# A change to a kernel

A Trainium2 kernel in Tile for eight cores. Each change is traced through the code before it is run; then its result is given, and at the end why.

## The inputs

From the reference program:

~~~python
kernel_name = 'mk_vit_tower_postln_d1_tok_img768_r4_ba472e'
~~~

The reference program's inputs, by name, type and shape, before any split over the cores:

~~~text
x: bfloat16 [16, 3, 112, 112]
L0_tok_W: bfloat16 [192, 768]
L0_tok_b: bfloat16 [192]
L0_attn_Wq: bfloat16 [192, 192]
L0_attn_Wk: bfloat16 [192, 192]
L0_attn_Wv: bfloat16 [192, 192]
L0_attn_Wu: bfloat16 [192, 192]
L0_attn_Wg: bfloat16 [36, 192]
L0_attn_Wo: bfloat16 [192, 192]
L0_attn_prior_mu: bfloat16 [1, 1, 12, 16]
L0_attn_prior_log_tau: bfloat16 [1, 1, 12, 1]
L0_ffn_gate_weight: bfloat16 [16, 192]
L0_ffn_Wg: bfloat16 [16, 768, 192]
L0_ffn_Wu: bfloat16 [16, 768, 192]
L0_ffn_Wd: bfloat16 [16, 192, 768]
L0_ffn_Ws_g: bfloat16 [384, 192]
L0_ffn_Ws_u: bfloat16 [384, 192]
L0_ffn_Ws_d: bfloat16 [192, 384]
~~~

## The kernel

This version passes the check below. Lines that stand in the diff are not repeated here, as marked.

~~~python
import ml_dtypes
import numpy as np
import concourse.bass as bass
from concourse import mybir
# ... lines 5 to 16 stand in the diff
        "L0_ffn_gate_weight": (M8, None),
        "L0_ffn_Wg": (M8, None, None),
        "L0_ffn_Wu": (M8, None, None),
        "L0_ffn_Wd": (M8, None, None),
# ... lines 21 to 97 stand in the diff
        P.dma_start(out=gw_in[:], in_=ins["L0_ffn_gate_weight"][:, :])
        wo_in = sb.tile([96, 2, D], bf, name="wo_in")
        Y.dma_start(out=wo_in[:], in_=ins["L0_attn_Wo"].rearrange("(a p) d -> p a d", p=96))
        eg_in = sb.tile([128, 2, 6, D], bf, name="eg_in")
        eu_in = sb.tile([128, 2, 6, D], bf, name="eu_in")
        ed_in = sb.tile([96, 2, 2, 768], bf, name="ed_in")
        for e in range(2):
            Y.dma_start(out=eg_in[:, e], in_=ins["L0_ffn_Wg"][e].rearrange("(f p) d -> p f d", p=128))
            Y.dma_start(out=eu_in[:, e], in_=ins["L0_ffn_Wu"][e].rearrange("(f p) d -> p f d", p=128))
            Y.dma_start(out=ed_in[:, e], in_=ins["L0_ffn_Wd"][e].rearrange("(a p) f -> p a f", p=96))
        sg_in = sb.tile([128, 3, D], bf, name="sg_in")
        su_in = sb.tile([128, 3, D], bf, name="su_in")
        sd_in = sb.tile([96, 2, 384], bf, name="sd_in")
# ... lines 111 to 333 stand in the diff
        def layernorm(src, dst, nm):
            st = sb.tile([NT, 6], f32, name="st" + nm)
            V.bn_stats(st[:], src)
            mv = sb.tile([NT, 2], f32, name="mv" + nm)
            V.bn_aggr(mv[:], st[:])
            rs = sb.tile([NT, 1], f32, name="rs" + nm)
            S.activation(rs[:], mv[:, 1:2], F.Ln, bias=epst[0:NT])
            S.activation(rs[:], rs[:], F.Exp, scale=-0.5)
# ... lines 342 to 347 stand in the diff
        h1T = sb.tile([96, 2, NT], bf, name="h1T")
        V.tensor_copy(h1T[:], pth[:])
        with tc.collective(replica_groups=groups, shared_outs=[hT_all[:], h_all[:]], sems=2) as cc:
            s1, s2 = cc.sems
            cc.remote_dma_broadcast_einops(hT_all[:], h1T[:], remote_sem=s1, repeat="R p c t -> S p c R t")
# ... lines 353 to 399 stand in the diff
            V.tensor_copy(xeT[:, e], px2[:])
        def cp(i, o, n):
            (V.tensor_copy if i % 2 == 0 else S.copy)(o, n)
        egT = sb.tile([96, 2, 2, 768], bf, name="egT")
        euT = sb.tile([96, 2, 2, 768], bf, name="euT")
        edT = sb.tile([128, 2, 6, D], bf, name="edT")
        n = 0
        for e in range(2):
            for (src, dst) in ((eg_in, egT), (eu_in, euT)):
                for a in range(2):
                    pt = fl.tile([96, 768], bf, name="pt", tag="fl")
                    for f in range(6):
                        T.transpose(pt[:, f * 128:(f + 1) * 128], src[:, e, f, a * 96:(a + 1) * 96], identb)
                    cp(n, dst[:, e, a], pt[:]); n += 1
            for q in range(2):
                pt = fl.tile([128, 3, D], bf, name="pt", tag="fl")
                for f in range(3):
                    for a in range(2):
                        T.transpose(pt[:, f, a * 96:(a + 1) * 96], ed_in[:, e, a, (q * 3 + f) * 128:(q * 3 + f + 1) * 128], identb[0:96, 0:96])
                cp(n, edT[:, e, q * 3:q * 3 + 3], pt[:]); n += 1
        sgT = sb.tile([96, 2, 384], bf, name="sgT")
        suT = sb.tile([96, 2, 384], bf, name="suT")
        sdT = sb.tile([128, 3, D], bf, name="sdT")
        for (src, dst) in ((sg_in, sgT), (su_in, suT)):
            pt = fl.tile([96, 2, 384], bf, name="pt", tag="fl")
            for a in range(2):
                for f in range(3):
                    T.transpose(pt[:, a, f * 128:(f + 1) * 128], src[:, f, a * 96:(a + 1) * 96], identb)
            cp(n, dst[:], pt[:]); n += 1
        pt = fl.tile([128, 3, D], bf, name="pt", tag="fl")
        for f in range(3):
            for a in range(2):
                T.transpose(pt[:, f, a * 96:(a + 1) * 96], sd_in[:, a, f * 128:(f + 1) * 128], identb[0:96, 0:96])
        cp(n, sdT[:], pt[:]); n += 1
        def silu_mul(dst, pgt, put):
# ... lines 435 to 441 stand in the diff
                T.matmul(pls[:], xeT[:, e, a], gwb[:, a, e, 0:1], start=(a == 0), stop=(a == 1))
            sc = sb.tile([NT, 1], f32, name=f"sc{e}")
            S.activation(sc[:], pls[:], F.Tanh, scale=0.5)
            V.tensor_scalar(sc[:], sc[:], 1.0, 0.5, A.add, A.mult)
            act = sb.tile([128, 6, NT], bf, name=f"act{e}")
            for q in range(2):
                pgt = pb.tile([128, 3, NT], f32, name="pgt", tag="big")
                put = pb.tile([128, 3, NT], f32, name="put", tag="big")
                for f in range(3):
                    fs = slice((q * 3 + f) * 128, (q * 3 + f + 1) * 128)
                    for a in range(2):
                        T.matmul(pgt[:, f], egT[:, e, a, fs], xeT[:, e, a], start=(a == 0), stop=(a == 1))
                for f in range(3):
                    fs = slice((q * 3 + f) * 128, (q * 3 + f + 1) * 128)
# ... lines 456 to 477 stand in the diff
        for f in range(3):
            for a in range(2):
                T.matmul(pgt[:, f], sgT[:, a, f * 128:(f + 1) * 128], h1T[:, a], start=(a == 0), stop=(a == 1))
        for f in range(3):
# ... lines 482 to 496 stand in the diff
                                           repeat="R (a b) f -> S (R a) b f", sizes={"a": 14, "b": 7})
            cc.wait_inc(s1, 16, acquire=[o_all[:]])
        Y.dma_start(out=outs[0].rearrange("n l d -> (n l d)").rearrange("(p f) -> p f", p=112), in_=o_all[:])
~~~

## The check

Each version is built for the chip and then run in the instruction-level simulator with its race detector on. The run must end, and the outputs must be finite and agree with the reference within bounds. A version can fail by a data race, a semaphore race, a deadlock, NaN or inf, wrong values, a read of memory that it has not written, or a refusal by the build. The simulator fills memory that was never written with NaN and refuses most reads of bytes that still belong to an earlier tile. Tile gives a tile its slot at its first write; tiles of one tag take their slots in the order in which the code first writes them, while other ready work may be reordered; a deadlock over slots is found when the kernel is built.

## Change 1, to the kernel above

~~~diff
--- before.py
+++ after.py
@@ -5,12 +5,13 @@
 from concourse.mybir import AluOpType as A, ActivationFunctionType as F, AxisListType as AX
 M8 = ("core_a", "core_b", "hbm")
 NT = 98
+MT = 113
 H = 12
 D = 192
 TP = 112
 NC = 7
-ACT_CH = (1, 3, 5)
-NACT = len(ACT_CH)
+NA = NC * TP
+ACT_CH = (0, 2, 4, 6)
 def input_shard_spec():
     return {
         "x": (M8, None, None, None),
@@ -21,77 +22,116 @@
     }
 def _tables():
     L, dh = 49, 16
-    t = np.arange(NT) % L
-    img = np.arange(NT) // L
-    same = img[:, None] == img[None, :]
+    row = np.arange(MT)
+    img = (row >= 64).astype(int)
+    t = row - 64 * img
+    valid = t < L
+    t = np.where(valid, t, 0)
+    same = (img[:, None] == img[None, :]) & valid[:, None] & valid[None, :]
     causal = (same & (t[:, None] <= t[None, :])).astype(np.float64)
+    causal[~valid, ~valid] = 1.0
     block = same.astype(np.float64) / L
-    n = (t + 1).astype(np.float64)
-    dmat = block - causal / n[None, :]
-    cen = np.eye(NT) - block
+    n = np.where(valid, t + 1, 1).astype(np.float64)
+    dmat = block - np.where(same, causal, 0.0) / n[None, :]
+    cen = np.where(same, np.eye(MT), 0.0) - block
     inv = 1.0 / 10000.0 ** (np.arange(0, dh, 2, dtype=np.float32) / np.float32(dh))
     ang = np.arange(L, dtype=np.float32)[:, None] * inv[None, :].astype(np.float32)
     cos = np.repeat(np.cos(ang), 2, axis=-1)[t]
     sin = np.repeat(np.sin(ang), 2, axis=-1)[t]
     sgn = np.concatenate([-np.ones(8), np.ones(8)])
     sin = sin * sgn[None, :]
-    cols = {}
-    parts = []
+    cols, parts = {}, []
     off = 0
     def add(name, a):
         nonlocal off
         a = np.asarray(a, dtype=np.float32)
-        full = np.zeros((128, a.shape[1]), np.float32)
+        full = np.zeros((MT, a.shape[1]), np.float32)
         full[: a.shape[0]] = a
         cols[name] = (off, off + a.shape[1])
         off += a.shape[1]
         parts.append(full)
-    add("ident", np.eye(NT))
+    add("ident", np.eye(MT))
     add("causal", causal)
     add("dmat", dmat)
     add("cen", cen)
-    add("cos", cos)
-    add("sin", sin)
     add("n", n[:, None])
     add("rn", (1.0 / n)[:, None])
     add("nepsrn", (-1e-12 / n)[:, None])
-    tab = np.concatenate(parts, axis=1)[:NT]
-    bt = np.zeros((128, 128 + NT + 2 * D), np.float32)
-    bt[:, :128] = np.eye(128)
-    bt[:NT, 128:128 + NT] = causal
+    kap = np.array([0.5 if q in ACT_CH else 1.0 for q in range(NC)])
+    w = TP * (NC - np.arange(NC))
+    cst = kap * (w - 1) + 0.5 * TP * np.array([sum(1 for r in ACT_CH if r < q) for q in range(NC)])
+    add("nkap", np.tile(-kap, (MT, 1)))
+    cr = np.zeros((MT, NC))
+    cr[0] = cst
+    add("cst", cr)
+    on = np.zeros((MT, TP))
+    on[0] = 1.0
+    add("one", on)
+    tab = np.concatenate(parts, axis=1)
+    bt = np.zeros((128, MT + 2 * D + 96 + 32), np.float32)
+    bt[:MT, 0:MT] = causal
     for c in range(2):
-        bt[:96, 128 + NT + c * D + c * 96:128 + NT + c * D + c * 96 + 96] = np.eye(96)
-    return np.ascontiguousarray(tab), cols, bt.astype(ml_dtypes.bfloat16)
+        bt[:96, MT + c * D + c * 96:MT + c * D + c * 96 + 96] = np.eye(96)
+    hb = np.arange(96) // 16
+    bt[:96, MT + 2 * D:MT + 2 * D + 96] = np.eye(96) - (hb[:, None] == hb[None, :]) / 16.0
+    bt[:MT, MT + 2 * D + 96:MT + 2 * D + 112] = cos
+    bt[:MT, MT + 2 * D + 112:] = sin
+    b16 = ml_dtypes.bfloat16
+    return np.ascontiguousarray(tab), cols, bt.astype(b16), np.eye(128, dtype=np.float32).astype(b16)
 def kernel(tc, ins, outs):
     nc = tc.nc
     bf, f32, i32 = mybir.dt.bfloat16, mybir.dt.float32, mybir.dt.int32
     V, S, P, T, Y = nc.vector, nc.scalar, nc.gpsimd, nc.tensor, nc.sync
-    tab_np, cols, bt_np = _tables()
+    tab_np, cols, bt_np, id_np = _tables()
     tab_d = nc.inline_tensor(tab_np, name="tab")
     bt_d = nc.inline_tensor(bt_np, name="bt")
+    id_d = nc.inline_tensor(id_np, name="idn")
     groups = [list(range(8))]
-    W_TAB = tab_np.shape[1]
     with tc.sbuf_pool(name="sb", bufs=1) as sb, tc.sbuf_pool(name="rot", bufs=2) as rot, \
             tc.psum_pool(name="pw", bufs=1) as pw, tc.psum_pool(name="fl", bufs=1) as fl, tc.psum_pool(name="pm", bufs=2) as pm, \
             tc.psum_pool(name="pb", bufs=4) as pb:
-        S.preload_act_table_set("natural_log_exp_and_others")
         xs = sb.tile([42, 1792], bf, name="xs")
         Y.dma_start(out=xs[:], in_=ins["x"].rearrange("n c (i pi) w -> (n c i) (pi w)", pi=16))
+        idt = sb.tile([128, 128], bf, name="idt")
+        S.dma_start(out=idt[:], in_=id_d[:])
         wt_in = sb.tile([96, 2, 768], bf, name="wt_in")
         S.dma_start(out=wt_in[:], in_=ins["L0_tok_W"].rearrange("(a p) k -> p a k", p=96))
-        bt = sb.tile([128, 128 + NT + 2 * D], bf, name="bt")
-        Y.dma_start(out=bt[:], in_=bt_d[:])
-        wq_in = sb.tile([96, 4, 2, D], bf, name="wq_in")
-        for i, nm in enumerate(["Wu", "Wq", "Wk", "Wv"]):
-            (S, Y, Y, Y)[i].dma_start(out=wq_in[:, i], in_=ins["L0_attn_" + nm].rearrange("(a p) d -> p a d", p=96))
+        S.preload_act_table_set("natural_log_exp_and_others")
         bcol = sb.tile([96, 2], bf, name="bcol")
         P.dma_start(out=bcol[:], in_=ins["L0_tok_b"].rearrange("(a p) -> p a", p=96))
-        lt = sb.tile([NT, H], bf, name="lt")
-        P.dma_start(out=lt[:], in_=ins["L0_attn_prior_log_tau"].rearrange("a b h d -> (a b) (h d)").to_broadcast([NT, H]))
-        mu = sb.tile([NT, D], bf, name="mu")
-        P.dma_start(out=mu[:], in_=ins["L0_attn_prior_mu"].rearrange("a b h d -> (a b) (h d)").to_broadcast([NT, D]))
-        tab = sb.tile([NT, W_TAB], f32, name="tab")
-        P.dma_start(out=tab[:], in_=tab_d[:])
+        wq_in = sb.tile([96, 4, 2, D], bf, name="wq_in")
+        def wload(i, nm):
+            Y.dma_start(out=wq_in[:, i], in_=ins["L0_attn_" + nm].rearrange("(a p) d -> p a d", p=96))
+        wload(0, "Wu")
+        bt = sb.tile([128, bt_np.shape[1]], bf, name="bt")
+        Y.dma_start(out=bt[:], in_=bt_d[:])
+        wload(1, "Wq")
+        wload(2, "Wk")
+        tab = sb.tile([MT, tab_np.shape[1]], f32, name="tab")
+        Y.dma_start(out=tab[:], in_=tab_d[:])
+        wload(3, "Wv")
+        def tb(name, p=MT):
+            a, b = cols[name]
+            return tab[0:p, a:b]
+        identf = tb("ident")
+        identb = idt[:]
+        causb = bt[0:MT, 0:MT]
+        idp = bt[0:96, MT:MT + 2 * D].rearrange("p (c d) -> p c d", c=2)
+        cenw = bt[0:96, MT + 2 * D:MT + 2 * D + 96]
+        cosb = bt[0:MT, MT + 2 * D + 96:MT + 2 * D + 112]
+        sinb = bt[0:MT, MT + 2 * D + 112:MT + 2 * D + 128]
+        xr = sb.tile([42, 7, 256], bf, name="xr")
+        xrv = xr[:].rearrange("p j (pi pj) -> p j pi pj", pi=16)
+        xsv = xs[:].rearrange("p (pi j pj) -> p j pi pj", pi=16, j=7)
+        V.tensor_copy(xrv[:, 0:4], xsv[:, 0:4])
+        S.copy(xrv[:, 4:6], xsv[:, 4:6])
+        P.tensor_copy(xrv[:, 6:7], xsv[:, 6:7])
+        hT = sb.tile([96, 2, 128], bf, name="hT")
+        P.memset(hT[:], 0.0)
+        lt = sb.tile([MT, H], bf, name="lt")
+        P.dma_start(out=lt[:], in_=ins["L0_attn_prior_log_tau"].rearrange("a b h d -> (a b) (h d)").to_broadcast([MT, H]))
+        mu = sb.tile([MT, D], bf, name="mu")
+        P.dma_start(out=mu[:], in_=ins["L0_attn_prior_mu"].rearrange("a b h d -> (a b) (h d)").to_broadcast([MT, D]))
         wg_in = sb.tile([36, D], bf, name="wg_in")
         P.dma_start(out=wg_in[:], in_=ins["L0_attn_Wg"][:, :])
         gw_in = sb.tile([2, D], bf, name="gw_in")
@@ -111,223 +151,230 @@
         Y.dma_start(out=sg_in[:], in_=ins["L0_ffn_Ws_g"].rearrange("(f p) d -> p f d", p=128))
         Y.dma_start(out=su_in[:], in_=ins["L0_ffn_Ws_u"].rearrange("(f p) d -> p f d", p=128))
         Y.dma_start(out=sd_in[:], in_=ins["L0_ffn_Ws_d"].rearrange("(a p) f -> p a f", p=96))
-        def tb(name, p=NT):
-            a, b = cols[name]
-            return tab[0:p, a:b]
-        identf = tb("ident")
-        identb = bt[:, 0:128]
-        causb = bt[0:NT, 128:128 + NT]
-        idp = bt[0:96, 128 + NT:].rearrange("p (c d) -> p c d", c=2)
-        xr = sb.tile([42, 7, 256], bf, name="xr")
-        xrv = xr[:].rearrange("p j (pi pj) -> p j pi pj", pi=16)
-        xsv = xs[:].rearrange("p (pi j pj) -> p j pi pj", pi=16, j=7)
-        V.tensor_copy(xrv[:, 0:3], xsv[:, 0:3])
-        S.copy(xrv[:, 3:5], xsv[:, 3:5])
-        P.tensor_copy(xrv[:, 5:7], xsv[:, 5:7])
-        cfp = sb.tile([NT, 2, H, 32], bf, name="cfp")
+        qkp = sb.tile([MT, 24, 32], bf, name="qkp")
+        P.memset(qkp[:], 0.0)
+        cfp = sb.tile([MT, 2, H, 32], bf, name="cfp")
         P.memset(cfp[:], 0.0)
-        qkp = sb.tile([NT, 24, 32], bf, name="qkp")
-        P.memset(qkp[:], 0.0)
         epst = sb.tile([128, 1], f32, name="epst")
         P.memset(epst[:], 1e-5)
-        lnb = sb.tile([NT, 1], f32, name="lnb")
+        lnb = sb.tile([MT, 1], f32, name="lnb")
         P.memset(lnb[:], float(10.0 * np.log(2.0)))
-        ones = sb.tile([TP, NT], bf, name="ones")
-        half = sb.tile([TP, NT], bf, name="half")
-        P.memset(ones[:], 1.0)
-        P.memset(half[:], 0.5)
-        corrb = sb.tile([1, TP, NC], bf, name="corrb")
-        P.memset(corrb[:], 0.0)
-        for r in ACT_CH:
-            P.memset(corrb[:, :, r], -0.5)
-        corrf = corrb[:].rearrange("o a b -> o (a b)")
-        slot_i = sb.tile([128, 1], i32, name="slot_i")
-        P.iota(slot_i[:], pattern=[[0, 1]], base=0, channel_multiplier=1)
-        slot = sb.tile([128, 1], f32, name="slot")
-        P.tensor_scalar(slot[:], slot_i[:], 0.5 * TP * NACT, None, A.subtract)
-        idx = sb.tile([TP, 8 * NT], i32, name="idx")
-        P.iota(idx[:], pattern=[[1, 8 * NT]], base=0, channel_multiplier=0)
+        am = sb.tile([MT, H, 64], bf, name="am")
+        P.memset(am[:], 0.0)
+        onec = sb.tile([TP, 2], bf, name="onec")
+        P.memset(onec[:, 0:1], 1.0)
+        P.memset(onec[:, 1:2], 0.5)
+        slot_i = sb.tile([TP, NT], i32, name="slot_i")
+        P.iota(slot_i[:], pattern=[[1, NT]], base=0, channel_multiplier=0)
+        slot = sb.tile([TP, NT], bf, name="slot")
+        P.tensor_copy(slot[:], slot_i[:])
+        idx = sb.tile([TP, NC, TP], i32, name="idx")
+        P.iota(idx[:], pattern=[[-1, NC], [-NC, TP]], base=1023, channel_multiplier=0)
         hT_all = sb.tile([96, 2, 8, NT], bf, name="hT_all")
         h_all = sb.tile([TP, NC, D], bf, name="h_all")
-        Yr = sb.tile([NT, 8, D], bf, name="Yr")
+        STr = [sb.tile([NT, 8, NT], bf, name=f"STr{e}") for e in range(2)]
+        oer = [sb.tile([NT, 8, D], bf, name=f"oer{e}") for e in range(2)]
         o_all = sb.tile([112, 7 * D], bf, name="o_all")
         wT = sb.tile([128, 6, D], bf, name="wT")
+        xT = sb.tile([128, 2, 7, 42], bf, name="xT")
         for g in range(2):
             pt = pb.tile([128, 3, D], bf, name="pt", tag="big")
             for c in range(3):
                 for a in range(2):
                     T.transpose(pt[:, c, a * 96:(a + 1) * 96], wt_in[:, a, g * 384:(g + 1) * 384][:, c::3], identb[0:96, 0:96])
             (V.tensor_copy if g == 0 else S.copy)(wT[:, g * 3:(g + 1) * 3], pt[:])
-        xT = sb.tile([128, 2, 7, 42], bf, name="xT")
         for g in range(2):
             pt = pb.tile([128, 7, 42], bf, name="ptx", tag="big")
             for j in range(7):
                 T.transpose(pt[:, j], xr[:, j, g * 128:(g + 1) * 128], identb[0:42, 0:42])
             (V.tensor_copy if g == 0 else S.copy)(xT[:, g], pt[:])
         xTv = xT[:].rearrange("p g j (n c i) -> p g c n i j", n=2, c=3)
-        hT = sb.tile([96, 2, NT], bf, name="hT")
+        hTc = sb.tile([96, 2, NT], bf, name="hTc")
         hTl = sb.tile([96, 2, NT], bf, name="hTl")
         hTf = sb.tile([96, 2, NT], f32, name="hTf")
         ph_ = pm.tile([96, 2, NT], f32, name="ph_", tag="sm")
         for a in range(2):
             for m in range(6):
                 T.matmul(ph_[:, a], wT[:, m, a * 96:(a + 1) * 96], xTv[:, m // 3, m % 3], start=(m == 0), stop=(m == 5))
+        hTp = hT[:].rearrange("p a (n t) -> p (a n) t", n=2)[:, :, 0:49]
         bb = bcol[:].unsqueeze(2).to_broadcast([96, 2, NT])
-        V.tensor_tensor(hT[:], ph_[:], bb, A.add)
-        V.tensor_tensor(hTf[:], ph_[:], bb, A.add)
-        P.tensor_tensor(hTl[:], hTf[:], hT[:], A.subtract)
-        aT = sb.tile([96, 2, 804], bf, name="aT")
-        for i in range(4):
+        V.tensor_tensor(hT[:].rearrange("p a (n t) -> p a n t", n=2)[:, :, :, 0:49], ph_[:].rearrange("p a (n t) -> p a n t", n=2),
+                        bcol[:].unsqueeze(2).unsqueeze(3).to_broadcast([96, 2, 2, 49]), A.add)
+        aT = sb.tile([96, 2, 612], bf, name="aT")
+        vT = sb.tile([96, 2, D], bf, name="vT")
+        for i in range(3):
             pt = pw.tile([96, 2, D], bf, name="pt", tag="wt")
             for a in range(2):
                 for b in range(2):
                     T.transpose(pt[:, b, a * 96:(a + 1) * 96], wq_in[:, i, a, b * 96:(b + 1) * 96], identb[0:96, 0:96])
-            (V.tensor_copy if i % 2 == 0 else S.copy)(aT[:, :, i * D:(i + 1) * D], pt[:])
+            (S.copy if i % 2 == 0 else V.tensor_copy)(aT[:, :, i * D:(i + 1) * D], pt[:])
+        pt = pw.tile([96, 2, D], f32, name="ptv", tag="wt")
+        for a in range(2):
+            for b in range(2):
+                T.matmul(pt[:, b, a * 96:(a + 1) * 96], wq_in[:, 3, a, b * 96:(b + 1) * 96], cenw, start=True, stop=True)
+        S.copy(vT[:], pt[:])
         pt = pw.tile([96, 2, 36], bf, name="pt", tag="wt")
         for b in range(2):
             T.transpose(pt[:, b], wg_in[:, b * 96:(b + 1) * 96], identb[0:36, 0:36])
-        V.tensor_copy(aT[:, :, 768:804], pt[:])
-        tau = sb.tile([NT, H], f32, name="tau")
+        S.copy(aT[:, :, 576:612], pt[:])
+        def proj(ps, w, c0, c1):
+            for a in range(2):
+                T.matmul(ps, hT[:, a, 0:MT], w[:, a, c0:c1], start=(a == 0), stop=(a == 1))
+        pu = pm.tile([MT, D], f32, name="pu", tag="sm")
+        proj(pu[:], aT, 0, 192)
+        u = sb.tile([MT, D], bf, name="u")
+        V.tensor_copy(u[:], pu[:])
+        V.tensor_tensor(hTf[:], ph_[:], bb, A.add)
+        P.tensor_copy(hTc[:], hTf[:])
+        P.tensor_tensor(hTl[:], hTf[:], hTc[:], A.subtract)
+        tau = sb.tile([MT, H], f32, name="tau")
         V.tensor_scalar(tau[:], lt[:], -50.0, 30.0, A.max, A.min)
         S.activation(tau[:], tau[:], F.Exp)
-        rden = sb.tile([NT, H], f32, name="rden")
+        taumu = sb.tile([MT, D], bf, name="taumu")
+        V.tensor_tensor(taumu[:].rearrange("p (h d) -> p h d", h=H), mu[:].rearrange("p (h d) -> p h d", h=H),
+                        tau[:].unsqueeze(2).to_broadcast([MT, H, 16]), A.mult)
+        pus = pm.tile([MT, D], f32, name="pus", tag="sm")
+        T.matmul(pus[:], causb, u[:], start=True, stop=False)
+        T.matmul(pus[:], identb[0:MT, 0:MT], taumu[:], start=False, stop=True)
+        pqk = pb.tile([MT, 24, 16], f32, name="pqk", tag="big")
+        proj(pqk[:].rearrange("p a b -> p (a b)"), aT, 192, 576)
+        qkb = sb.tile([MT, 24, 16], bf, name="qkb")
+        S.copy(qkb[:], pqk[:])
+        pvg = pb.tile([MT, 228], f32, name="pvg", tag="big")
+        proj(pvg[:, 0:36], aT, 576, 612)
+        proj(pvg[:, 36:228], vT, 0, 192)
+        prod = sb.tile([MT, H, 16], f32, name="prod")
+        V.tensor_tensor(prod[:].rearrange("p a b -> p (a b)"), pus[:], u[:], A.mult)
+        sraw = sb.tile([MT, H], f32, name="sraw")
+        V.tensor_reduce(sraw[:], prod[:], AX.X, A.add)
+        rden = sb.tile([MT, H], f32, name="rden")
         V.tensor_scalar(rden[:], tau[:], tb("n"), -4.0, A.add, A.mult)
         V.reciprocal(rden[:], rden[:])
-        taumu = sb.tile([NT, D], bf, name="taumu")
-        V.tensor_tensor(taumu[:].rearrange("p (h d) -> p h d", h=H), mu[:].rearrange("p (h d) -> p h d", h=H),
-                        tau[:].unsqueeze(2).to_broadcast([NT, H, 16]), A.mult)
-        def proj(ps, c0, c1):
-            for a in range(2):
-                T.matmul(ps, hT[:, a], aT[:, a, c0:c1], start=(a == 0), stop=(a == 1))
-        pu = pm.tile([NT, D], f32, name="pu", tag="sm")
-        proj(pu[:], 0, 192)
-        u = sb.tile([NT, D], bf, name="u")
-        V.tensor_copy(u[:], pu[:])
-        pus = pm.tile([NT, D], f32, name="pus", tag="sm")
-        T.matmul(pus[:], identb[0:NT, 0:NT], taumu[:], start=True, stop=False)
-        T.matmul(pus[:], causb, u[:], start=False, stop=True)
-        pqk = pb.tile([NT, 24, 16], f32, name="pqk", tag="big")
-        proj(pqk[:].rearrange("p a b -> p (a b)"), 192, 576)
-        pvg = pb.tile([NT, 228], f32, name="pvg", tag="big")
-        proj(pvg[:], 576, 804)
-        prod = sb.tile([NT, H, 16], f32, name="prod")
-        V.tensor_tensor(prod[:].rearrange("p a b -> p (a b)"), pus[:], u[:], A.mult)
-        sraw = sb.tile([NT, H], f32, name="sraw")
-        V.tensor_reduce(sraw[:], prod[:], AX.X, A.add)
-        ep = sb.tile([NT, 2, H], f32, name="ep")
+        ep = sb.tile([MT, 2, H], f32, name="ep")
         V.tensor_tensor(ep[:, 1], sraw[:], rden[:], A.mult)
-        psT = pm.tile([H, NT], f32, name="psT", tag="sm")
-        T.transpose(psT[:], ep[:, 1], identf[0:NT, 0:NT])
+        psT = pm.tile([H, MT], f32, name="psT", tag="sm")
+        T.transpose(psT[:], ep[:, 1], identf)
         mx = sb.tile([H, 2], f32, name="mx")
-        V.tensor_reduce(mx[:], psT[:].rearrange("h (n l) -> h n l", n=2), AX.X, A.max, negate=True)
-        pe = pm.tile([NT, H], f32, name="pe", tag="sm")
-        T.matmul(pe[:], identf[0:NT, 0:NT], ep[:, 1], start=True, stop=False)
-        mxb = sb.tile([H, 2, 49], f32, name="mxb")
-        V.tensor_copy(mxb[:], mx[:].unsqueeze(2).to_broadcast([H, 2, 49]))
-        T.matmul(pe[:], mxb[:].rearrange("h n l -> h (n l)"), identf[0:H, 0:H], start=False, stop=True)
+        V.tensor_reduce(mx[:, 0:1], psT[:, 0:49], AX.X, A.max, negate=True)
+        V.tensor_reduce(mx[:, 1:2], psT[:, 64:113], AX.X, A.max, negate=True)
+        pe = pm.tile([MT, H], f32, name="pe", tag="sm")
+        T.matmul(pe[:], identf, ep[:, 1], start=True, stop=False)
+        mxb = sb.tile([H, 2, 64], f32, name="mxb")
+        V.tensor_copy(mxb[:], mx[:].unsqueeze(2).to_broadcast([H, 2, 64]))
+        T.matmul(pe[:], mxb[:].rearrange("h n l -> h (n l)")[:, 0:MT], identf[0:H, 0:H], start=False, stop=True)
         S.activation(ep[:, 0], pe[:], F.Exp)
-        qk = sb.tile([NT, 24, 16], f32, name="qk")
-        t2 = sb.tile([NT, 24, 16], f32, name="t2")
-        cosb = tb("cos").unsqueeze(1).to_broadcast([NT, 24, 16])
-        sinv = tb("sin")
-        V.tensor_tensor(qk[:], pqk[:], cosb, A.mult)
-        V.tensor_tensor(t2[:, :, 0:8], pqk[:, :, 8:16], sinv[:, 0:8].unsqueeze(1).to_broadcast([NT, 24, 8]), A.mult)
-        V.tensor_tensor(t2[:, :, 8:16], pqk[:, :, 0:8], sinv[:, 8:16].unsqueeze(1).to_broadcast([NT, 24, 8]), A.mult)
+        qk = sb.tile([MT, 24, 16], bf, name="qk")
+        t2 = sb.tile([MT, 24, 16], bf, name="t2")
+        V.tensor_tensor(t2[:, :, 0:8], qkb[:, :, 8:16], sinb[:, 0:8].unsqueeze(1).to_broadcast([MT, 24, 8]), A.mult)
+        V.tensor_tensor(t2[:, :, 8:16], qkb[:, :, 0:8], sinb[:, 8:16].unsqueeze(1).to_broadcast([MT, 24, 8]), A.mult)
+        V.tensor_tensor(qk[:], qkb[:], cosb.unsqueeze(1).to_broadcast([MT, 24, 16]), A.mult)
         V.tensor_tensor(qkp[:, :, 0:16], qk[:], t2[:], A.add)
-        sq = sb.tile([NT, 24, 16], f32, name="sq")
+        sq = sb.tile([MT, 24, 16], f32, name="sq")
         S.activation(sq[:], qkp[:, :, 0:16], F.Square)
-        ss = sb.tile([NT, 24], f32, name="ss")
+        ss = sb.tile([MT, 24], f32, name="ss")
         V.tensor_reduce(ss[:], sq[:], AX.X, A.add)
         V.tensor_scalar(ss[:], ss[:], 1e-24, float(2.0 ** 20), A.max, A.mult)
-        nrm = sb.tile([NT, 24], f32, name="nrm")
+        nrm = sb.tile([MT, 24], f32, name="nrm")
         S.activation(nrm[:], ss[:], F.Ln)
         S.activation(nrm[:], nrm[:], F.Exp, scale=-0.5, bias=lnb[:])
-        eg = sb.tile([NT, H, 2], f32, name="eg")
-        S.activation(eg[:], pvg[:, 192:228].rearrange("p (h g) -> p h g", g=3)[:, :, 0:2], F.Exp, scale=-1.0)
-        V.tensor_scalar(eg[:], eg[:], 1.0, None, A.add)
-        sig = sb.tile([NT, H, 2], f32, name="sig")
+        eg = sb.tile([MT, H, 2], f32, name="eg")
+        S.activation(eg[:], pvg[:, 0:36].rearrange("p (h g) -> p h g", g=3)[:, :, 0:2], F.Exp, scale=-1.0)
+        P.tensor_scalar(eg[:], eg[:], 1.0, None, A.add)
+        vc = sb.tile([MT, H, 16], bf, name="vc")
+        S.copy(vc[:].rearrange("p h d -> p (h d)"), pvg[:, 36:228])
+        sig = sb.tile([MT, H, 2], f32, name="sig")
         V.reciprocal(sig[:], eg[:])
-        bet = sb.tile([NT, H], f32, name="bet")
-        V.tensor_tensor(bet[:], sig[:, :, 0], sig[:, :, 1], A.subtract)
-        V.scalar_tensor_tensor(bet[:], bet[:], tb("rn"), nrm[:, 0:H], A.mult, A.mult)
-        shn = sb.tile([NT, H], f32, name="shn")
-        V.tensor_tensor(shn[:], sig[:, :, 1], nrm[:, 0:H], A.mult)
-        V.tensor_copy(cfp[:, 0, :, 1], bet[:])
-        V.tensor_copy(cfp[:, 1, :, 2], nrm[:, H:24])
-        vm = sb.tile([NT, H], f32, name="vm")
-        V.tensor_reduce(vm[:], pvg[:, 0:192].rearrange("p (h d) -> p h d", h=H), AX.X, A.add)
-        vc = sb.tile([NT, H, 16], bf, name="vc")
-        V.scalar_tensor_tensor(vc[:], vm[:].unsqueeze(2).to_broadcast([NT, H, 16]), -1.0 / 16.0,
-                               pvg[:, 0:192].rearrange("p (h d) -> p h d", h=H), A.mult, A.add)
-        ptq = pw.tile([128, 6, NT], bf, name="ptq", tag="wt")
+        bet0 = sb.tile([MT, H], f32, name="bet0")
+        P.tensor_tensor(bet0[:], sig[:, :, 0], sig[:, :, 1], A.subtract)
+        ptq = pw.tile([128, 6, 128], bf, name="ptq", tag="wt")
         for g in range(6):
-            T.transpose(ptq[:, g], qkp[:, g * 4:(g + 1) * 4].rearrange("p a b -> p (a b)"), identb[0:NT, 0:NT])
-        qkT = sb.tile([128, 6, NT], bf, name="qkT")
-        V.tensor_copy(qkT[:], ptq[:])
-        qkm = sb.tile([NT, 4, 3, NT], bf, name="qkm")
-        for b in range(4):
-            pq = pb.tile([NT, 3, NT], f32, name="pq", tag="big")
-            for g in range(3):
-                T.matmul(pq[:, g], qkT[32 * b:32 * b + 32, 3 + g], qkT[32 * b:32 * b + 32, g], start=True, stop=True)
-            V.tensor_tensor(qkm[:, b], pq[:], causb.unsqueeze(1).to_broadcast([NT, 3, NT]), A.mult)
-        pst = pm.tile([NT, 60], f32, name="pst", tag="sm")
+            T.transpose(ptq[:, g, 0:MT], qkp[:, g * 4:(g + 1) * 4].rearrange("p a b -> p (a b)"), identb[0:MT, 0:MT])
+        qkT = sb.tile([128, 6, MT], bf, name="qkT")
+        V.tensor_copy(qkT[:, 0:3], ptq[:, 0:3, 0:MT])
+        S.copy(qkT[:, 3:6], ptq[:, 3:6, 0:MT])
+        qkm = sb.tile([MT, H, 49], bf, name="qkm")
+        cau = sb.tile([MT, 49], bf, name="cau")
+        P.tensor_copy(cau[0:64], causb[0:64, 0:49])
+        P.tensor_copy(cau[64:MT], causb[64:MT, 64:MT])
+        bet = sb.tile([MT, H], f32, name="bet")
+        V.scalar_tensor_tensor(bet[:], bet0[:], tb("rn"), nrm[:, 0:H], A.mult, A.mult)
+        shn = sb.tile([MT, H], f32, name="shn")
+        P.tensor_tensor(shn[:], sig[:, :, 1], nrm[:, 0:H], A.mult)
+        P.tensor_copy(cfp[:, 0, :, 1], bet[:])
+        P.tensor_copy(cfp[:, 1, :, 2], nrm[:, H:24])
+        def scores(src, half):
+            pq = pb.tile([MT, 6, 49], f32, name="pq", tag="big")
+            for i in range(6):
+                h = half * 6 + i
+                g, b = h // 4, h % 4
+                for n, (lo, hi) in enumerate(((0, 64), (64, MT))):
+                    T.matmul(pq[lo:hi, i], src[32 * b:32 * b + 32, 3 + g, lo:hi], src[32 * b:32 * b + 32, g, 64 * n:64 * n + 49],
+                             start=True, stop=True)
+            return pq
+        for half in range(2):
+            pq = scores(qkT, half)
+            V.tensor_tensor(qkm[:, half * 6:half * 6 + 6], pq[:], cau[:].unsqueeze(1).to_broadcast([MT, 6, 49]), A.mult)
+        pst = pm.tile([MT, 60], f32, name="pst", tag="sm")
         ep2 = ep[:].rearrange("p a h -> p (a h)")
         T.matmul(pst[:, 0:12], tb("causal"), ep[:, 0], start=True, stop=True)
         T.matmul(pst[:, 12:36], tb("dmat"), ep2, start=True, stop=True)
         T.matmul(pst[:, 36:60], tb("cen"), ep2, start=True, stop=True)
-        ra = sb.tile([NT, H], f32, name="ra")
+        ra = sb.tile([MT, H], f32, name="ra")
         V.tensor_scalar(ra[:], pst[:, 0:12], 1e-12, None, A.add)
         V.reciprocal(ra[:], ra[:])
-        al = sb.tile([NT, H], f32, name="al")
+        al = sb.tile([MT, H], f32, name="al")
         V.tensor_tensor(al[:], ra[:], shn[:], A.mult)
-        g1 = sb.tile([NT, H], f32, name="g1")
+        g1 = sb.tile([MT, H], f32, name="g1")
         V.scalar_tensor_tensor(g1[:], pst[:, 12:24], tb("nepsrn"), al[:], A.add, A.mult)
-        g2 = sb.tile([NT, H], f32, name="g2")
+        g2 = sb.tile([MT, H], f32, name="g2")
         V.tensor_tensor(g2[:], pst[:, 24:36], bet[:], A.mult)
         V.tensor_tensor(cfp[:, 0, :, 2], g1[:], g2[:], A.add)
-        V.tensor_copy(cfp[:, 0, :, 0], al[:])
+        P.tensor_copy(cfp[:, 0, :, 0], al[:])
         V.tensor_tensor(cfp[:, 1, :, 0:2], pst[:, 36:60].rearrange("p (a h) -> p h a", a=2),
-                        nrm[:, H:24].unsqueeze(2).to_broadcast([NT, H, 2]), A.mult)
-        ptc = pw.tile([128, 6, NT], bf, name="ptc", tag="wt")
+                        nrm[:, H:24].unsqueeze(2).to_broadcast([MT, H, 2]), A.mult)
+        ptc = pw.tile([128, 6, 128], bf, name="ptc", tag="wt")
         for g in range(6):
-            T.transpose(ptc[:, g], cfp[:, g // 3, (g % 3) * 4:(g % 3) * 4 + 4].rearrange("p a b -> p (a b)"), identb[0:NT, 0:NT])
-        cT = sb.tile([128, 6, NT], bf, name="cT")
-        V.tensor_copy(cT[:, 0:3], ptc[:, 0:3])
-        S.copy(cT[:, 3:6], ptc[:, 3:6])
-        am = sb.tile([NT, 4, 3, NT], bf, name="am")
-        for b in range(4):
-            pq = pb.tile([NT, 3, NT], f32, name="pq", tag="big")
-            for g in range(3):
-                T.matmul(pq[:, g], cT[32 * b:32 * b + 32, 3 + g], cT[32 * b:32 * b + 32, g], start=True, stop=True)
-            V.tensor_tensor(am[:, b], pq[:], qkm[:, b], A.mult)
-        po = pm.tile([NT, H, 16], f32, name="po", tag="sm")
-        for b in range(4):
-            for g in range(3):
-                h = g * 4 + b
-                T.matmul(po[:, h], am[:, b, g], vc[:, h], start=True, stop=True)
-        osq = sb.tile([NT, H, 16], f32, name="osq")
+            T.transpose(ptc[:, g, 0:MT], cfp[:, g // 3, (g % 3) * 4:(g % 3) * 4 + 4].rearrange("p a b -> p (a b)"), identb[0:MT, 0:MT])
+        cT = sb.tile([128, 6, MT], bf, name="cT")
+        V.tensor_copy(cT[:, 0:3], ptc[:, 0:3, 0:MT])
+        S.copy(cT[:, 3:6], ptc[:, 3:6, 0:MT])
+        for half in range(2):
+            pq = scores(cT, half)
+            V.tensor_tensor(am[:, half * 6:half * 6 + 6, 0:49], pq[:], qkm[:, half * 6:half * 6 + 6], A.mult)
+        po = pm.tile([MT, H, 16], f32, name="po", tag="sm")
+        for h in range(H):
+            T.matmul(po[0:64, h], am[0:49, h, 0:64], vc[0:49, h], start=True, stop=True)
+            T.matmul(po[64:MT, h], am[64:MT, h, 0:49], vc[64:MT, h], start=True, stop=True)
+        osq = sb.tile([MT, H, 16], f32, name="osq")
         S.activation(osq[:], po[:], F.Square)
-        ovar = sb.tile([NT, H], f32, name="ovar")
+        ovar = sb.tile([MT, H], f32, name="ovar")
         V.tensor_reduce(ovar[:], osq[:], AX.X, A.add)
-        S.activation(ovar[:], ovar[:], F.Ln, scale=1.0 / 16.0, bias=epst[0:NT])
+        S.activation(ovar[:], ovar[:], F.Ln, scale=1.0 / 16.0, bias=epst[0:MT])
         S.activation(ovar[:], ovar[:], F.Exp, scale=-0.5)
-        on = sb.tile([NT, H, 16], bf, name="on")
-        V.tensor_tensor(on[:], po[:], ovar[:].unsqueeze(2).to_broadcast([NT, H, 16]), A.mult)
+        on = sb.tile([MT, H, 16], bf, name="on")
+        V.tensor_tensor(on[:], po[:], ovar[:].unsqueeze(2).to_broadcast([MT, H, 16]), A.mult)
         woT = sb.tile([96, 2, D], bf, name="woT")
         pt = pw.tile([96, 2, D], bf, name="pt", tag="wt")
         for a in range(2):
             for b in range(2):
                 T.transpose(pt[:, b, a * 96:(a + 1) * 96], wo_in[:, a, b * 96:(b + 1) * 96], identb[0:96, 0:96])
         S.copy(woT[:], pt[:])
-        pto = pw.tile([96, 2, NT], bf, name="pto", tag="wt")
+        pg = pw.tile([96, 2, 2], bf, name="pg", tag="wt")
+        for a in range(2):
+            T.transpose(pg[:, a], gw_in[:, a * 96:(a + 1) * 96], identb[0:2, 0:2])
+        gwc = sb.tile([96, 2, 2], bf, name="gwc")
+        S.copy(gwc[:], pg[:])
+        gwb = sb.tile([96, 2, 2, TP], bf, name="gwb")
+        P.tensor_copy(gwb[:], gwc[:].unsqueeze(3).to_broadcast([96, 2, 2, TP]))
+        pto = pw.tile([96, 2, 128], bf, name="pto", tag="wt")
         onf = on[:].rearrange("p a b -> p (a b)")
         for a in range(2):
-            T.transpose(pto[:, a], onf[:, a * 96:(a + 1) * 96], identb[0:NT, 0:NT])
+            T.transpose(pto[:, a, 0:MT], onf[:, a * 96:(a + 1) * 96], identb[0:MT, 0:MT])
         oT = sb.tile([96, 2, NT], bf, name="oT")
-        V.tensor_copy(oT[:], pto[:])
+        V.tensor_copy(oT[:].rearrange("p a (n t) -> p a n t", n=2), pto[:].rearrange("p a (n t) -> p a n t", n=2)[:, :, :, 0:49])
         px = pm.tile([NT, D], f32, name="px", tag="sm")
         for a in range(2):
-            T.matmul(px[:], hT[:, a], idp[:, a], start=(a == 0), stop=False)
+            T.matmul(px[:], hTc[:, a], idp[:, a], start=(a == 0), stop=False)
             T.matmul(px[:], hTl[:, a], idp[:, a], start=False, stop=False)
         for a in range(2):
             T.matmul(px[:], oT[:, a], woT[:, a], start=False, stop=(a == 1))
@@ -342,6 +389,7 @@
             V.tensor_scalar(dst, src, mv[:, 0:1], rs[:], A.subtract, A.mult)
         h1 = sb.tile([NT, D], bf, name="h1")
         layernorm(px[:], h1[:], "a")
+        S.preload_act_table_set("silu_and_others")
         pth = pw.tile([96, 2, NT], bf, name="pth", tag="wt")
         for a in range(2):
             T.transpose(pth[:, a], h1[:, a * 96:(a + 1) * 96], identb[0:NT, 0:NT])
@@ -353,47 +401,47 @@
             cc.remote_dma_broadcast_einops(h_all[:], h1[:], remote_sem=s2, repeat="R (a b) f -> S (R a) b f", sizes={"a": 14, "b": 7})
             cc.wait_inc(s1, 16, acquire=[hT_all[:]])
             cc.wait_inc(s2, 16, acquire=[h_all[:]])
-        pg = pw.tile([96, 2, 2], bf, name="pg", tag="wt")
-        for a in range(2):
-            T.transpose(pg[:, a], gw_in[:, a * 96:(a + 1) * 96], identb[0:2, 0:2])
-        gwb = sb.tile([96, 2, 2, TP], bf, name="gwb")
-        V.tensor_copy(gwb[:], pg[:].unsqueeze(3).to_broadcast([96, 2, 2, TP]))
-        Lk = sb.tile([TP, 2, 8 * NT], i32, name="Lk")
-        pLc = pm.tile([TP, 16], f32, name="pLc", tag="sm")
-        Lc = sb.tile([TP, 2, 8], f32, name="Lc")
-        ST = sb.tile([NT, 2, 8 * NT], bf, name="ST")
+        Lk = sb.tile([TP, 2, NA], i32, name="Lk")
+        Lc = sb.tile([TP, 2, NC], f32, name="Lc")
+        acc = sb.tile([TP, 2, NC], f32, name="acc")
+        rank = sb.tile([TP, 2, NC], f32, name="rank")
         Sm = sb.tile([TP, 2, NC, NT], bf, name="Sm")
         xeT = sb.tile([96, 2, 2, NT], bf, name="xeT")
+        hv = [hT_all[:, a].rearrange("p r t -> p (r t)").rearrange("p (r b) -> p b r", b=NC) for a in range(2)]
+        halves = ((0, 4), (4, 7))
         for e in range(2):
             Lf = Lk[:, e].bitcast(f32)
-            for hf in range(2):
-                pl = pb.tile([TP, 4 * NT], f32, name="pl", tag="big")
+            pLc = pm.tile([TP, 8], f32, name="pLc", tag="sm")
+            for (b0, b1) in halves:
+                pl = pb.tile([TP, (b1 - b0) * TP], f32, name="pl", tag="big")
                 for a in range(2):
-                    T.matmul(pl[:], gwb[:, a, e], hT_all[:, a, 4 * hf:4 * hf + 4], start=(a == 0), stop=(a == 1))
-                cs = slice(hf * 4 * NT, (hf + 1) * 4 * NT)
-                V.scalar_tensor_tensor(Lk[:, e, cs], pl[:].bitcast(i32), -1024, idx[:, cs], A.bitwise_and, A.bitwise_or)
+                    T.matmul(pl[:], gwb[:, a, e], hv[a][:, b0:b1], start=(a == 0), stop=(a == 1))
+                cs = slice(b0 * TP, b1 * TP)
+                V.scalar_tensor_tensor(Lk[:, e, cs], pl[:].bitcast(i32), -1024, idx[:, b0:b1].rearrange("p b r -> p (b r)"),
+                                       A.bitwise_and, A.bitwise_or)
+                for r in range(b0, b1):
+                    T.transpose(pLc[:, r:r + 1], Lf[0:1, r * TP:(r + 1) * TP], identf[0:1, 0:1])
+            V.tensor_copy(Lc[:, e], pLc[:, 0:NC])
+            pc = pm.tile([TP, 8], f32, name="pc", tag="sm")
+            G = []
             for r in range(NC):
-                T.transpose(pLc[:, e * 8 + r:e * 8 + r + 1], Lf[0:1, r::NC], identf[0:1, 0:1])
-            V.tensor_copy(Lc[:, e, 0:NC], pLc[:, e * 8:e * 8 + NC])
-            pr = [pb.tile([NT, 4 * NT], f32, name="pr", tag="big") for _ in range(2)]
-            for hf in range(2):
-                T.matmul(pr[hf][:], ones[0:1, :], corrf[:, hf * 4 * NT:(hf + 1) * 4 * NT], start=True, stop=False)
+                w = NA - r * TP
+                g = rot.tile([TP, w], bf, name=f"G{r}")
+                G.append(g)
+                if r in ACT_CH:
+                    S.activation(g[:], Lf[:, r * TP:], F.Sign, scale=-1.0, bias=Lc[:, e, r:r + 1], accum_out=acc[:, e, r:r + 1])
+                else:
+                    V.tensor_scalar(g[:], Lf[:, r * TP:], Lc[:, e, r:r + 1], 0.0, A.is_lt, A.add, accum_out=acc[:, e, r:r + 1])
+                T.matmul(pc[:, r:r + 1], tb("one", 1), tb("cst", 1)[:, r:r + 1], start=True, stop=(r == 0))
+                for q in range(r):
+                    k = 1 if q in ACT_CH else 0
+                    T.matmul(pc[:, r:r + 1], G[q][:, (r - q) * TP:(r - q + 1) * TP], onec[:, k:k + 1], start=False, stop=(q == r - 1))
+            tmp = sb.tile([TP, NC], f32, name=f"tmp{e}")
+            V.tensor_tensor(tmp[:], acc[:, e], tb("nkap", TP), A.mult)
+            V.tensor_tensor(rank[:, e], tmp[:], pc[:, 0:NC], A.add)
+            px2 = pm.tile([96, 2, NT], f32, name="px2", tag="sm")
             for r in range(NC):
-                G = rot.tile([TP, 8 * NT], bf, name="G", bufs=4)
-                if r in ACT_CH:
-                    S.activation(G[:], Lf, F.Sign, scale=-1.0, bias=Lc[:, e, r:r + 1])
-                else:
-                    V.tensor_scalar(G[:], Lf, Lc[:, e, r:r + 1], None, A.is_lt)
-                for hf in range(2):
-                    T.matmul(pr[hf][:], (half if r in ACT_CH else ones)[:], G[:, hf * 4 * NT:(hf + 1) * 4 * NT],
-                             start=False, stop=(r == NC - 1))
-            for hf in range(2):
-                V.tensor_scalar(ST[:, e, hf * 4 * NT:(hf + 1) * 4 * NT], pr[hf][:], slot[0:NT], None, A.is_equal)
-            pS = pw.tile([TP, NC, NT], bf, name="pS", tag="wt")
-            for r in range(NC):
-                T.transpose(pS[:, r], ST[:, e, r::NC], identb[0:NT, 0:NT])
-            (S.copy if e == 0 else V.tensor_copy)(Sm[:, e], pS[:])
-            px2 = pm.tile([96, 2, NT], f32, name="px2", tag="sm")
+                V.tensor_scalar(Sm[:, e, r], slot[:], rank[:, e, r:r + 1], None, A.is_equal)
             for a in range(2):
                 for r in range(NC):
                     T.matmul(px2[:, a], h_all[:, r, a * 96:(a + 1) * 96], Sm[:, e, r], start=(r == 0), stop=(r == NC - 1))
@@ -435,7 +483,8 @@
             sgt = rot.tile([128, 3, NT], bf, name="sgt")
             S.activation(sgt[:], pgt, F.Silu)
             V.tensor_tensor(dst, put, sgt[:], A.mult)
-        oe = sb.tile([NT, 2, D], bf, name="oe")
+        oe = [sb.tile([NT, D], bf, name=f"oe{e}") for e in range(2)]
+        ST = [sb.tile([NT, 8, NT], bf, name=f"ST{e}") for e in range(2)]
         for e in range(2):
             pls = pm.tile([NT, 1], f32, name="pls", tag="sm")
             for a in range(2):
@@ -456,22 +505,20 @@
                     for a in range(2):
                         T.matmul(put[:, f], euT[:, e, a, fs], xeT[:, e, a], start=(a == 0), stop=(a == 1))
                 silu_mul(act[:, q * 3:q * 3 + 3], pgt[:], put[:])
+            pS = pw.tile([NT, NC, TP], bf, name="pS", tag="wt")
+            for r in range(NC):
+                T.transpose(pS[:, r], Sm[:, e, r], identb[0:TP, 0:TP])
+            S.copy(ST[e][:].rearrange("p s t -> p (s t)").rearrange("p (r b) -> p b r", b=NC), pS[:])
             pd = pm.tile([NT, D], f32, name="pd", tag="sm")
             for f in range(6):
                 T.matmul(pd[:], act[:, f], edT[:, e, f], start=(f == 0), stop=(f == 5))
-            V.tensor_scalar(oe[:, e], pd[:], sc[:], None, A.mult)
-        Yl = sb.tile([NT, 8, D], bf, name="Yl")
-        for r2 in range(4):
-            py = pb.tile([NT, 2, D], f32, name="py", tag="big")
-            for r in range(2):
-                rr = r2 * 2 + r
-                for e in range(2):
-                    T.matmul(py[:, r], ST[:, e, rr * NT:(rr + 1) * NT], oe[:, e], start=(e == 0), stop=(e == 1))
-            cp(r2, Yl[:, r2 * 2:r2 * 2 + 2], py[:])
-        with tc.collective(replica_groups=groups, shared_outs=[Yr[:]], sems=1) as cc:
-            (s1,) = cc.sems
-            cc.remote_dma_broadcast_einops(Yr[:], Yl[:], remote_sem=s1, rearrange="R p S f -> S p R f")
-            cc.wait_inc(s1, 16, acquire=[Yr[:]])
+            V.tensor_scalar(oe[e][:], pd[:], sc[:], None, A.mult)
+            with tc.collective(replica_groups=groups, shared_outs=[STr[e][:], oer[e][:]], sems=2) as cc:
+                s1, s2 = cc.sems
+                cc.remote_dma_broadcast_einops(STr[e][:], ST[e][:], remote_sem=s1, rearrange="R p S f -> S p R f")
+                cc.remote_dma_broadcast_einops(oer[e][:], oe[e][:], remote_sem=s2, repeat="R p f -> S p R f")
+                cc.wait_inc(s1, 16, acquire=[STr[e][:]])
+                cc.wait_inc(s2, 16, acquire=[oer[e][:]])
         hs = sb.tile([128, 3, NT], bf, name="hs")
         pgt = pb.tile([128, 3, NT], f32, name="pgt", tag="big")
         put = pb.tile([128, 3, NT], f32, name="put", tag="big")
@@ -482,15 +529,16 @@
             for a in range(2):
                 T.matmul(put[:, f], suT[:, a, f * 128:(f + 1) * 128], h1T[:, a], start=(a == 0), stop=(a == 1))
         silu_mul(hs[:], pgt[:], put[:])
+        S.preload_act_table_set("natural_log_exp_and_others")
         pz = pm.tile([NT, D], f32, name="pz", tag="sm")
+        T.matmul(pz[:], identb[0:NT, 0:NT], h1[:], start=True, stop=False)
         for f in range(3):
-            T.matmul(pz[:], hs[:, f], sdT[:, f], start=(f == 0), stop=False)
-        for r in range(8):
-            T.matmul(pz[:], identb[0:NT, 0:NT], Yr[:, r], start=False, stop=(r == 7))
-        z2 = sb.tile([NT, D], f32, name="z2")
-        V.tensor_tensor(z2[:], pz[:], h1[:], A.add)
+            T.matmul(pz[:], hs[:, f], sdT[:, f], start=False, stop=False)
+        for e in range(2):
+            for r in range(8):
+                T.matmul(pz[:], STr[e][:, r], oer[e][:, r], start=False, stop=(e == 1 and r == 7))
         of = sb.tile([NT, D], bf, name="of")
-        layernorm(z2[:], of[:], "b")
+        layernorm(pz[:], of[:], "b")
         with tc.collective(replica_groups=groups, shared_outs=[o_all[:]], sems=1) as cc:
             (s1,) = cc.sems
             cc.remote_dma_broadcast_einops(o_all[:].rearrange("p (b f) -> p b f", b=7), of[:], remote_sem=s1,
~~~

### Trace

1. The hunks, in order.
 - Constants: `MT = 113`, `NA = 784`, `ACT_CH = (0, 2, 4, 6)`.
 - `_tables`: images move to rows 0..48 and 64..112. New columns are `nkap`, `cst`, `one`; `bt` gains cosine, sine and a centring matrix; the identity becomes `idt`.
 - Loads: reordered, with `xr` copies split 4/2/1. `hT` is zeroed and `am` is now cleared. `onec`, `slot`, `idx` [112, 7, 112], `STr`, `oer` are new.
 - Attention: tiles have 113 rows, `vT` is centred through a matmul, and `scores` packs six heads into one `pq`. `qkm` and `am` are indexed by head. `po` is built in two partition ranges.
 - Routing: a triangular rank count in `acc` and `pc`, with `Sm` built directly.
 - Tail: `ST[e]` and `oe[e]` are broadcast per expert. The sum is done in `pz`.

2. Padding. `P.memset(hT[:], 0.0)` precedes the write of columns 0..48 and 64..112, so 49..63 are zero. Padding rows have u = 0, and `ss` is clamped by `1e-24`. `causal[~valid, ~valid] = 1.0` sets the diagonal of padding rows, so `pst[:, 0:12]` there is an exponential rather than 0 before the reciprocal. That exponential is exp(-max). It would need a maximum near -88 to overflow, which nothing printed suggests. `dmat` and `cen` are masked by `same`, so padding contributes zero.

3. Transposes to 113 columns. The Trainium skill's PSUM page says an odd count of 2-byte elements zeroes the half-word after the last. In `ptq[:, g, 0:MT]` that is column 113 of a 128-column row, and readers stop at 112. `ptc` and `pto` have the same stride. Closed.

4. Rank arithmetic. Block r, position i is token 7i + r. `hv` gives "b r" order, `idx` gives 1023 - b - 7r, and `h_all` holds token (14R + a)·7 + b at row 14R + a, slot b. These agree.
 - r = 0: w = 784 and ACT. acc = less - greater, so greater = 0.5·783 - 0.5·acc. `cst[0]` = 391.5, which matches.
 - r = 1: w = 672, DVE. greater within blocks ≥ 1 is 671 - acc. Block 0 adds 0.5·(2g - 112) = g - 56, and `cst` adds 56. Right.
 - r = 6: w = 112, ACT. `cst` = 55.5 + 56·3, with ACT blocks 0, 2, 4 earlier. Right.
 Each `pc` column completes its group before the next `start=True`, so cleared bits cost nothing.

5. PSUM slots. `pw` 1, `fl` 1, `pm` 2, `pb` 4 make eight banks, unchanged. The largest tile is `pl`, 448·4 = 1792 bytes; `pS` is 7·112·2 = 1568 bytes. In `pm`, is `ph_` held when `pus` needs its slot? `V.tensor_tensor(hTf[:], ph_[:], bb, A.add)` is its last read and does not depend on `pus`. `pLc` ends at the `Lc` copy, before `px2`. No cycle.

6. Engine legality of moved operations. `eg`, `bet0`, `shn`, `cfp`, `cau` and `gwb` on `P` read only SBUF; `gwb` now goes through `gwc`. `V.tensor_tensor(rank[:, e], tmp[:], pc[:, 0:NC], A.add)` has one PSUM input. `acc` is fp32. All close.

7. The `scores` matmuls. In the passing code each b has its own tile: `for b in range(4): pq = pb.tile(...)`, and its three matmuls all read rows 32b..32b+31, one row tile per bank. The new loop takes one `pq` = [113, 6, 49] fp32, 6·49·4 = 1176 bytes, one bank. By hand for half 0:
 - i = 0: g = 0, b = 0, operands on rows 0..31, output `pq[0:64, 0]`, then `pq[64:113, 0]`.
 - i = 1: b = 1, rows 32..63, output `pq[0:64, 1]`, same bank and quadrants 0 and 1.
 - i = 2: b = 2, rows 64..95, same bank.
 - i = 3: b = 3, rows 96..127, same bank.
 - i = 4, 5: b = 0, 1 again with g = 1.
 Half 1 starts at h = 6, so b = 2, 3, 0, 1, 2, 3.
 The columns are disjoint, so is the bank safe? The skill's PSUM page says two TensorE writes from different row tiles of one tiling mode into one bank and quadrant raise a collision even so: error 1004 from four fp32 columns, and here there are 49.

8. Does anything order them? All are on the TensorE queue, with no instruction of another engine between them that they depend on. Tile leaves two TensorE instructions to queue order and names different row tiles into one bank as the exception, each needing its own PSUM tile. The skill's TensorE page gives tiles of different row groups starting about 4 ns apart and running together. A 49-column matmul streams about 20 ns at 2.4 GHz and then drains. So i = 0 on rows 0..31 and i = 1 on rows 32..63 overlap in quadrants 0 and 1. The intervening `pq[64:MT, 0]` matmul shares rows 0..31 with its predecessor, but it is not a wait for the next head. The question stays open against the kernel: a PSUM bank conflict. It recurs with `cT`.

9. `po`. `am[0:49]` is in the lower row half and writes `po[0:64]`; `am[64:MT]` is in the upper and writes `po[64:MT]`. They use different quadrants of one bank, and the measured rule on that page is per bank and quadrant. Columns 49..63 of `am` are zero from the memset, so rows 49..63 of `po` are written as zero. This is lesser than step 7.

10. Tail. `STr[e]` and `oer[e]` are separate per expert, each with its own semaphore waited to 16 under `acquire`. `pz` sums identity·h1, three shared chunks and 16 products, with the last stop at e = 1, r = 7. All bytes are written before reading. The `Yr` wait went with its only reader.

11. Weighing. Arithmetic, padding, slots and exchanges close. What remains is the loss of the one-bank-per-row-tile arrangement in `scores`, met on every schedule because the row tiles alternate head by head in one bank. The doubt is whether the detector models overlap of TensorE row tiles. The forecast is a PSUM bank conflict at the first `pq` of `scores(qkT, 0)`.

Verdict before the run: it fails with a data race (chance of passing: 30 in 100).

### Result

The version failed with a data race.

~~~text
concourse.bass_interp.WorkerRaceCondition: Worker process crashed during simulation: 1 (exit code 1), 2 (exit code 1), 3 (exit code 1), 4 (exit code 1), 5 (exit code 1), 6 (exit code 1), 7 (exit code 1), 8 (exit code 1)
Worker 1 raised bass_rust.PsumBankConflict: PSUM bank conflict (core 0): PE WRITE(pq_359) and the earlier PE WRITE(pq_359) both use PSUM bank 6, partitions 0-31, and nothing orders them: the earlier instruction is PE instruction #188 and engine PE is only synchronized with PE instructions through #175. PSUM collision: two Tensor Engine matmuls from different row tiles (stationary operands at SBUF partitions 0 and 32, tiling mode 32x64) write the same PSUM bank quadrant (partitions 0-63 and 0-63) without ordering. The PE array runs different row tiles of one tiling mode concurrently; on trn2 th [cut]
Prior Instruction I-360 :  PE Matmult out=[dt.float32@pq_359_set:[[294, 64], [1, 49]]] in=[dt.bfloat16@qkT_346_set:[[678, 32], [1, 49]], dt.bfloat16@qkT_346_set+339:[[678, 32], [1, 64]]] start_tensor_calc=True stop_tensor_calc=True tile_size=(32, 64) tile_position=(0, 0) ldweights=False  layer=timed_kernel
Current Instruction I-362 :  PE Matmult out=[dt.float32@pq_359_set+49:[[294, 64], [1, 49]]] in=[dt.bfloat16@qkT_346_set+21696:[[678, 32], [1, 49]], dt.bfloat16@qkT_346_set+22035:[[678, 32], [1, 64]]] start_tensor_calc=True stop_tensor_calc=True tile_size=(32, 64) tile_position=(32, 0) ldweights=False  layer=timed_kernel
Prior Instruction Traceback:
File "kernel.py", line 315, in kernel
pq = scores(qkT, half)
File "kernel.py", line 311, in scores
T.matmul(pq[lo:hi, i], src[32 * b:32 * b + 32, 3 + g, lo:hi], src[32 * b:32 * b + 32, g, 64 * n:64 * n + 49],
~~~

## Trying a fix

Steps 7 and 8 found it: PE writes I-360 and I-362, operands at partitions 0 and 32, meet unordered in `pq_359`, bank 6; the reported overlap is partitions 0-31. The cut hides nothing needed. Each row tile needs its own `pq`, for `qkT` and `cT` alike.

~~~diff
--- before.py
+++ after.py
@@ -303,16 +303,14 @@
         P.tensor_copy(cfp[:, 0, :, 1], bet[:])
         P.tensor_copy(cfp[:, 1, :, 2], nrm[:, H:24])
-        def scores(src, half):
-            pq = pb.tile([MT, 6, 49], f32, name="pq", tag="big")
-            for i in range(6):
-                h = half * 6 + i
-                g, b = h // 4, h % 4
+        def scores(src, b):
+            pq = pb.tile([MT, 3, 49], f32, name="pq", tag="big")
+            for g in range(3):
                 for n, (lo, hi) in enumerate(((0, 64), (64, MT))):
-                    T.matmul(pq[lo:hi, i], src[32 * b:32 * b + 32, 3 + g, lo:hi], src[32 * b:32 * b + 32, g, 64 * n:64 * n + 49],
+                    T.matmul(pq[lo:hi, g], src[32 * b:32 * b + 32, 3 + g, lo:hi], src[32 * b:32 * b + 32, g, 64 * n:64 * n + 49],
                              start=True, stop=True)
             return pq
-        for half in range(2):
-            pq = scores(qkT, half)
-            V.tensor_tensor(qkm[:, half * 6:half * 6 + 6], pq[:], cau[:].unsqueeze(1).to_broadcast([MT, 6, 49]), A.mult)
+        for b in range(4):
+            pq = scores(qkT, b)
+            V.tensor_tensor(qkm[:, b::4], pq[:], cau[:].unsqueeze(1).to_broadcast([MT, 3, 49]), A.mult)
         pst = pm.tile([MT, 60], f32, name="pst", tag="sm")
         ep2 = ep[:].rearrange("p a h -> p (a h)")
@@ -339,7 +337,7 @@
         V.tensor_copy(cT[:, 0:3], ptc[:, 0:3, 0:MT])
         S.copy(cT[:, 3:6], ptc[:, 3:6, 0:MT])
-        for half in range(2):
-            pq = scores(cT, half)
-            V.tensor_tensor(am[:, half * 6:half * 6 + 6, 0:49], pq[:], qkm[:, half * 6:half * 6 + 6], A.mult)
+        for b in range(4):
+            pq = scores(cT, b)
+            V.tensor_tensor(am[:, b::4, 0:49], pq[:], qkm[:, b::4], A.mult)
         po = pm.tile([MT, H, 16], f32, name="po", tag="sm")
         for h in range(H):
~~~

Each `pq` now takes writes from one row tile, and a reused slot waits for the Vector read of its last tile. Head h = 4g + b lands at `b::4`, so `po` reads the same heads. Eight `pq` tiles rotate through four `pb` slots without a cycle, at 588 bytes each. The main risk is a second fault hidden behind this one, in `po`, the rank counts or the new broadcasts; it weighs moderately. Chance of passing: 80 in 100.

The patched version passed the check.

The run confirms that one `pq` per row tile clears the conflict for `qkT` and `cT`; the patched version was not run on a chip. It cures the fault and gives up packing six heads in one tile. `po` still takes two row tiles in one bank, a place to mend. The forecast's "waits for the Vector read of its last tile" does not fit `pqk` and `pvg`, which ScalarE reads.

## Why change 1 failed

The deciding rule is on the Trainium skill's PSUM page: different row tiles of one tiling mode may not write one bank and quadrant at once, disjoint columns included. Tile adds queue order only. Before the change, one `pq` per `b` kept each bank to one row tile at a time. A chip would be harmed: the page measured error 1004 at four or more fp32 columns, and these writes have 49.

The trace in hindsight. The forecast was right, and steps 7 and 8 decided it.

The result settles the doubt of step 11: the detector does model overlap of TensorE row tiles. Step 9 is not contradicted: the patched version still writes `po[0:64, h]` from rows starting at 0 and `po[64:MT, h]` from rows starting at 64, in different quadrants of one tile. The pass does not settle what a chip does there. Step 9 leaned on the measured quadrant rule further than it reaches: the clean runs on different quadrants of one bank were between different engines, while the vendor's sentence on row tiles quoted on that page rules out the same bank at the same time. Step 2 rested on a guess about the size of the maximum. Step 1 calls `slot` and `idx` new, but both stood in the kernel before the change, which gave them other shapes and contents.

To carry over. When TensorE outputs are regrouped into one PSUM tile, list the start partition of each matmul's stationary operand: matmuls from different row tiles of one tiling mode that nothing orders must not write one bank and quadrant, even at disjoint columns, and a separate PSUM tile for each row tile is the safe form.
